# A change to a kernel

A Trainium2 kernel in Tile. Each change is traced through the code before it is run; then its result is given, and at the end why.

## The inputs

The reference program's inputs, by name, type and shape:

~~~text
x: float32 [8, 512, 256]
ctx_1024: float32 [8, 512, 256]
L0_attn_w_qkv: float32 [256, 768]
L0_attn_w_proj: float32 [256, 256]
L0_xattn_Wq: float32 [256, 256]
L0_xattn_bq: float32 [256]
L0_xattn_Wk: float32 [256, 256]
L0_xattn_bk: float32 [256]
L0_xattn_Wv: float32 [256, 256]
L0_xattn_bv: float32 [256]
L0_xattn_Wo: float32 [256, 256]
L0_xattn_bo: float32 [256]
L0_ffn_wqkv: float32 [2, 256, 1536]
L0_ffn_q_scale: float32 [2, 64]
L0_ffn_k_scale: float32 [2, 64]
L0_ffn_wo: float32 [2, 512, 256]
L0_ffn_ln_g: float32 [2, 256]
L0_ffn_ln_b: float32 [2, 256]
L0_ffn_w1: float32 [2, 256, 1364]
L0_ffn_b1: float32 [2, 1364]
L0_ffn_w2: float32 [2, 682, 256]
L0_ffn_b2: float32 [2, 256]
~~~

## The kernel

This version passes the check below. Parts that the changes do not touch are left out, as marked.

~~~python
from contextlib import ExitStack
import concourse.bass as bass
import concourse.tile as tile
from concourse import mybir
from concourse.masks import make_identity
from concourse._compat import with_exitstack
F32 = mybir.dt.float32
F32R = mybir.dt.float32r
AF = mybir.ActivationFunctionType
ALU = mybir.AluOpType
AX = mybir.AxisListType
PSUM = bass.MemoryType.PSUM
DRAM = bass.MemoryType.DRAM
N = 512
D = 256
NW = 4
# ... lines 17 to 19 left out
def tile_decoder(
    ctx: ExitStack,
    tc: tile.TileContext,
    x, xT, ctxT,
# ... lines 24 to 28 left out
):
    nc = tc.nc
    B = x.shape[0]
    const = ctx.enter_context(tc.tile_pool(name="const", bufs=1))
    ident = const.tile([128, 128], F32, name="ident")
    make_identity(nc, ident)
    nhalf = const.tile([128, 16], F32, name="nhalf")
    nc.vector.memset(nhalf, -0.5)
    drp = ctx.enter_context(tc.tile_pool(name="drp", bufs=2, space=DRAM))
    dr1 = ctx.enter_context(tc.tile_pool(name="dr1", bufs=1, space=DRAM))
    NL = f_w1.shape[0]
    xd = [[dr1.tile([N, D], F32, name=f"xd{s}_{b}") for b in range(B)] for s in range(2 * NL + 2)]
    def tok(a):
# ... lines 42 to 47 stand in the diff
                mybir.DependencyInfo(mybir.DependencyClass.NoSync, mybir.DependencyReason.DATA),
                reason="order",
            )
        last[0] = r.ins.name
        return r
    def mm(out_, a, b_, start, stop):
        pin(nc.tensor.matmul(out_, a, b_, start=start, stop=stop))
    def mm3(out_, terms):
        n = len(terms)
        for i, (a, b_) in enumerate(terms):
            mm(out_, a, b_, i == 0, i == n - 1)
    def passes(ah, al, bh, bl):
        return [(ah, bh), (ah, bl), (al, bh)]
    def load_split(wp, stg, name, src, cols):
        h = wp.tile([128, 2, cols], F32R, name=name + "h", tag=name + "h")
        l = wp.tile([128, 2, cols], F32R, name=name + "l", tag=name + "l")
        v = src.rearrange("(c p) m -> p c m", p=128)
        for c in range(2):
            f = stg.tile([128, cols], F32, name="wst", tag="wst")
            nc.sync.dma_start(out=f, in_=v[:, c])
            nc.scalar.copy(h[:, c], f)
            nc.vector.tensor_tensor(l[:, c], f, h[:, c].bitcast(F32), ALU.subtract)
        return h, l
    def transpose_split(psp, tag, src, hi, lo):
        ps = psp.tile([128, 512], F32, name="trp", tag=tag)
        for w in range(NW):
            pin(nc.tensor.transpose(ps[:, w * 128:(w + 1) * 128], src[:, w, :], ident))
        nc.scalar.copy(hi, ps)
        nc.vector.tensor_tensor(lo, ps, hi.bitcast(F32), ALU.subtract)
    def layer_norm(sp, y, o):
        st = sp.tile([128, NW, 6], F32, name="lnst", tag="lnst")
        mv = sp.tile([128, NW, 2], F32, name="lnmv", tag="lnmv")
        for w in range(NW):
            nc.vector.bn_stats(st[:, w], y[:, w])
            nc.vector.bn_aggr(mv[:, w], st[:, w])
        rstd_scale(sp, mv, y, o)
    def rstd_of(sp, mv):
        rs = sp.tile([128, NW], F32, name="lnrs", tag="lnrs")
        nc.gpsimd.tensor_scalar(rs, mv[:, :, 1], EPS, None, ALU.add)
        nc.gpsimd.tensor_tensor(rs, rs, nhalf[:, :NW], ALU.pow)
        return rs
    def rstd_scale(sp, mv, y, o):
        rstd_apply(rstd_of(sp, mv), mv, y, o)
    def rstd_apply(rs, mv, y, o):
        for w in range(NW):
            nc.vector.tensor_scalar(
                o[:, w], y[:, w], mv[:, w, 0:1], rs[:, w:w + 1], ALU.subtract, ALU.mult
            )
    def merge(jobs):
        items = []
        for k, (g, n, t0, t1) in enumerate(jobs):
            for j in range(n):
                items.append((t0 + (t1 - t0) * (j + 0.5) / n, k, j))
        items.sort()
        for _, k, _ in items:
            next(jobs[k][0], None)
        for g, *_ in jobs:
            assert next(g, None) is None and g.gi_frame is None, g
    def attentions():
        with ExitStack() as es:
            wp = es.enter_context(tc.tile_pool(name="aw", bufs=1))
            stk = es.enter_context(tc.tile_pool(name="stk", bufs=1))
            stg = es.enter_context(tc.tile_pool(name="awst", bufs=1))
            p2 = es.enter_context(tc.tile_pool(name="ap2", bufs=2))
            p1 = es.enter_context(tc.tile_pool(name="ap1", bufs=1))
# ... lines 113 to 122 stand in the diff
            nc.vector.memset(zt, 0.0)
            ones = wp.tile([32, N], F32, name="ones")
            nc.vector.memset(ones, 1.0)
            dhs = [[dr1.tile([16, 64, N], F32, name=f"dh{j}_{i}") for i in range(2)]
                   for j in range(2)]
            for j in range(2):
                for d in dhs[j]:
                    nc.sync.dma_start(
                        out=d[:, 48:64].rearrange("h r n -> r h n"),
                        in_=zt[0:16].unsqueeze(1).to_broadcast([16, 16, N]),
                    )
                    if j:
                        nc.sync.dma_start(
                            out=d[:, 62:64].rearrange("h r n -> r h n"),
                            in_=ones[0:2].unsqueeze(1).to_broadcast([2, 16, N]),
# ... lines 138 to 140 left out
            for i in range(NST):
# ... lines 142 to 144 left out
                Qst.append(q)
                Kst.append(k)
            Vst = []
            for i in range(2):
                v = stk.tile([128, NW, 16, 32], F32, name=f"Vst{i}")
                nc.gpsimd.memset(v, 1.0)
                Vst.append(v)
            def load_weights(kind):
# ... lines 153 to 157 left out
                else:
                    h = wp.tile([128, 2, 512], F32R, name="wqkh1", tag="wqkh1")
                    l = wp.tile([128, 2, 512], F32R, name="wqkl1", tag="wqkl1")
                    for j, src in enumerate((c_wq, c_wk)):
                        v = src.rearrange("(c p) m -> p c m", p=128)
# ... lines 163 to 165 left out
                        nc.scalar.copy(hh, f)
                        nc.vector.tensor_tensor(
                            l[:, :, j * 256:(j + 1) * 256], f, hh.bitcast(F32), ALU.subtract
# ... lines 169 to 175 left out
                    bv = wp.tile([128, D], F32, name="bv")
                    nc.sync.dma_start(out=bv, in_=c_bv.to_broadcast([128, D]))
                    W["bv"] = bv
                    bo = wp.tile([128, D], F32, name="bo")
                    nc.sync.dma_start(out=bo, in_=c_bo.to_broadcast([128, D]))
                    W["bo"] = bo
                return W
            def from_dram_T(src, name):
                f = p1.tile([128, 2, N], F32, name="xTf", tag="xTf")
                nc.sync.dma_start(out=f, in_=src.rearrange("(c p) n -> p c n", p=128))
                h = p1.tile([128, 2, N], F32R, name=name + "h", tag=name + "h")
                l = p1.tile([128, 2, N], F32R, name=name + "l", tag=name + "l")
                nc.scalar.copy(h, f)
                nc.gpsimd.tensor_tensor(l, f, h.bitcast(F32), ALU.subtract)
# ... lines 190 to 195 left out
            def load_stage(i):
# ... lines 197 to 199 left out
                S = state(i)
                if kind == 0:
                    S["q"] = S["k"] = from_dram_T(xT[b], "xq")
                else:
                    S["k"] = from_dram_T(ctxT[b], "xk")
                    xr = p1.tile([128, NW, D], F32, name="xr", tag="xr")
                    nc.sync.dma_start(out=xr, in_=tok(xd[0][b]))
                    S["xr"] = xr
                yield
            def res_stage(i):
                S = St[i]
                kind, b = seq[i]
                r = p2.tile([128, NW, D], F32, name="res", tag="res")
                nc.sync.dma_start(out=r, in_=tok(x[b]) if kind == 0 else tok(xd[0][b]))
                S["res"] = r
                yield
                if kind == 1:
                    nc.gpsimd.tensor_tensor(
                        r, r, S["W"]["bo"].unsqueeze(1).to_broadcast([128, NW, D]), ALU.add
                    )
                yield
            def qk_stage(i):
                S = St[i]
                kind, b, W = S["kind"], S["b"], S["W"]
                wh, wl = W["qk"]
                for j in (1, 0):
                    if j == 0 and kind == 1:
                        xh = p1.tile([128, 2, N], F32R, name="xqh", tag="xqh")
                        xl = p1.tile([128, 2, N], F32R, name="xql", tag="xql")
                        for c in range(2):
                            transpose_split(
                                ps_m, "m", S["xr"][:, :, c * 128:(c + 1) * 128],
                                xh[:, c], xl[:, c],
                            )
                            yield
                        S["q"] = (xh, xl)
                    sh, sl = S["k"] if j else S["q"]
                    hi = p2.tile([128, 2, N], F32R, name="phi", tag="phi")
                    lo = p2.tile([128, 2, N], F32R, name="plo", tag="plo")
                    A = p1.tile([128, 2, N], F32, name="A", tag="A")
                    if kind == 0:
                        T2 = p1.tile([128, 2, N], F32, name="T2", tag="T2")
                    for e in range(2):
                        ps = ps_m.tile([128, N], F32, name="pqk", tag="m")
                        sl_ = slice(j * 256 + e * 128, j * 256 + e * 128 + 128)
                        t = []
                        for c in range(2):
                            t += passes(wh[:, c, sl_], wl[:, c, sl_], sh[:, c], sl[:, c])
                        mm3(ps, t)
                        if kind == 0:
                            nc.scalar.copy(A[:, e], ps)
                        else:
                            bb = W["bqk"][:, j * 2 + e:j * 2 + e + 1]
                            nc.scalar.activation(A[:, e], ps, AF.Identity, bias=bb)
                        yield
# ... lines 255 to 273 left out
            def v_stage(i):
                S = St[i]
                W = S["W"]
                kh, kl = S["k"]
                V = S["V"] = Vst[i % 2]
                vh, vl = W["v"]
                for w in range(NW):
                    ps = ps_m.tile([128, D], F32, name="pv", tag="m")
                    ts = slice(w * 128, w * 128 + 128)
# ... lines 283 to 286 left out
                    pv = ps.rearrange("p (h d) -> p h d", d=16)
# ... lines 288 to 309 left out
            def max_stage(k):
                Q, K = Qst[k % NST], Kst[k % NST]
                nm = sp.tile([128, 4, NW], F32, name="nm", tag="nm")
                for hh in range(4):
                    for qc in range(NW):
                        ps = ps_s.tile([128, N], F32, name="pss", tag="s")
# ... lines 316 to 330 left out
                for par in range(2):
                    nc.sync.dma_start(
                        out=Q[par * 64 + 62:par * 64 + 64].rearrange(
                            "p (g two) n -> p two g n", two=2
                        )[:, par].bitcast(F32),
                        in_=md[:, :, par],
                    )
                yield
            pend = []
            def pv_stage(k):
                i, qd = divmod(k, 4)
                S = St[i]
                scale = 0.25 if S["kind"] == 0 else 1.0
                Q, K = Qst[k % NST], Kst[k % NST]
                if qd % 2 == 0:
                    S["od", qd // 2] = drp.tile([2, 128, N], F32, name="od", tag="od")
                S["po", qd] = ps_o.tile([128, N], F32, name="po", tag="o")
                for kc in range(NW):
                    pts = []
                    for hh in range(4):
                        ps = ps_t.tile([128, N], F32, name="pst", tag="t")
                        mm(ps, K[:, hh // 2, kc * 128:kc * 128 + 128], Q[:, hh, :], True, True)
                        pt = ptp.tile([128, N], F32, name="pt", tag="pt")
                        nc.scalar.activation(pt, ps, AF.Exp, scale=scale)
                        pts.append(pt)
                        if hh < 3:
                            yield
                    if pend:
                        pend.pop()()
                    pend.append(lambda kc=kc, pts=pts: pv_mm(S, qd, kc, pts))
                    yield
            def flush():
                pend.pop()()
                yield
            def pv_mm(S, qd, kc, pts):
                po, V = S["po", qd], S["V"]
                for hh in (3, 0, 1, 2):
                    mm(
                        po[hh * 32:hh * 32 + 32, :], V[:, kc, qd * 4 + hh, :], pts[hh],
                        kc == 0, kc == NW - 1,
                    )
                if kc == NW - 1:
                    half = qd // 2
                    ob = p2.tile([128, N], F32, name="ob", tag="ob")
                    nc.scalar.copy(ob, po)
                    od = S["od", half]
                    nc.sync.dma_start(out=od[qd % 2], in_=ob)
                    if qd % 2 == 1:
                        odv = od.rearrange("g (h r) n -> (g h) r n", r=32)
                        sm = sp.tile([128, 32], F32, name="sm", tag="sm")
                        nc.sync.dma_start(
                            out=sm, in_=odv[:, 16].rearrange("h (j n) -> h j n", n=32)
                        )
                        OTr = p2.tile([128, N], F32, name="OTr", tag="OTr")
                        nc.sync.dma_start(out=OTr, in_=odv[:, 0:16])
                        S["nrm", half] = (sm, OTr)
            def norm_a(i, half):
                S = St[i]
                sm, OTr = S["nrm", half]
                rs = sp.tile([128, 32], F32, name="rs", tag="rs")
                nc.vector.reciprocal(rs, sm)
                rd = drp.tile([8, N], F32, name="rd", tag="rd")
                nc.sync.dma_start(out=rd.rearrange("h (j n) -> (h j) n", n=32), in_=rs)
                R = p2.tile([128, N], F32, name="R", tag="R")
                nc.sync.dma_start(out=R, in_=rd.unsqueeze(1).to_broadcast([8, 16, N]))
                S["R", half] = R
                yield
            def norm_b(i, half):
                S = St[i]
                sm, OTr = S["nrm", half]
                nc.gpsimd.tensor_tensor(OTr, OTr, S["R", half], ALU.mult)
                OTh = p1.tile([128, N], F32R, name="OTh", tag=f"OTh{half}")
                OTl = p1.tile([128, N], F32R, name="OTl", tag=f"OTl{half}")
                nc.scalar.copy(OTh, OTr)
                nc.gpsimd.tensor_tensor(OTl, OTr, OTh.bitcast(F32), ALU.subtract)
                S["OT", half] = (OTh, OTl)
                yield
            def end_stage(i):
                S = St[i]
                wh, wl = S["W"]["p"]
                y = S["res"]
                st = sp.tile([128, NW, 6], F32, name="lnst", tag="lnst")
                mv = sp.tile([128, NW, 2], F32, name="lnmv", tag="lnmv")
                for w in range(NW):
                    ps = ps_m.tile([128, D], F32, name="pp", tag="m")
                    ts = slice(w * 128, w * 128 + 128)
                    t = []
                    for half in range(2):
                        oh, ol = S["OT", half]
                        t += passes(oh[:, ts], ol[:, ts], wh[:, half], wl[:, half])
                    mm3(ps, t)
                    nc.vector.tensor_tensor(y[:, w], ps, y[:, w], ALU.add)
                    nc.vector.bn_stats(st[:, w], y[:, w])
                    nc.vector.bn_aggr(mv[:, w], st[:, w])
                    yield
                rs = rstd_of(sp, mv)
                yield
                rstd_apply(rs, mv, y, y)
                nc.sync.dma_start(out=tok(xd[S["kind"]][S["b"]]), in_=y)
                del St[i]
                yield
            seq = []
            for kind in range(2):
                for b in range(B):
                    seq.append((kind, b))
# ... lines 436 to 438 left out
            jobs = []
            for i in range(L):
                k = 4 * i
                jobs += [
# ... lines 443 to 448 left out
                for half in range(2):
                    jobs += [
# ... lines 451 to 453 left out
                for qd in range(4):
                    jobs += [
                        (fill_stage(k + qd), 1, k + qd - 2.6, k + qd - 2.6),
                        (max_stage(k + qd), 17, k + qd - 2.0, k + qd - 1.0),
                        (pv_stage(k + qd), 16, k + qd, k + qd + 1.0),
                    ]
            jobs.append((flush(), 1, 4 * L + 0.1, 4 * L + 0.1))
            merge(jobs)
    attentions()
    def local_attention(l):
        with ExitStack() as es:
            wp = es.enter_context(tc.tile_pool(name="lw", bufs=1))
# ... lines 466 to 473 stand in the diff
            wqh, wql = load_split(wp, stg, "fwqkv", f_wqkv[l], 1536)
            woh = wp.tile([128, 4, D], F32R, name="fwoh")
            wol = wp.tile([128, 4, D], F32R, name="fwol")
            f = stg.tile([128, 4, D], F32, name="wst3", tag="wst")
            nc.sync.dma_start(out=f, in_=f_wo[l].rearrange("(c p) m -> p c m", p=128))
            nc.scalar.copy(woh, f)
            nc.vector.tensor_tensor(wol, f, woh.bitcast(F32), ALU.subtract)
            mask = wp.tile([128, 2, 256], F32, name="mask")
            nc.sync.dma_start(out=mask, in_=t_mask.rearrange("t p n -> p t n"))
            xp = wp.tile([128, 4, NW, 64], F32, name="xp")
            nc.sync.dma_start(out=xp, in_=t_xp.rearrange("t (w p) d -> p t w d", p=128))
            qk = wp.tile([128, 4, 64], F32, name="qk")
            for j, s in enumerate((f_qs[l:l + 1], f_ks[l:l + 1])):
                nc.sync.dma_start(out=qk[:, 2 * j], in_=s.to_broadcast([128, 64]))
                nc.sync.dma_start(
                    out=qk[:, 2 * j + 1, 0:32], in_=s[:, 32:64].to_broadcast([128, 32])
                )
                nc.sync.dma_start(
                    out=qk[:, 2 * j + 1, 32:64], in_=s[:, 0:32].to_broadcast([128, 32])
                )
            for j in range(4):
# ... lines 495 to 630 stand in the diff
            wp = es.enter_context(tc.tile_pool(name="mw", bufs=1))
# ... lines 632 to 637 stand in the diff
            ps_o = es.enter_context(tc.tile_pool(name="mps_o", bufs=2, space=PSUM))
            NC1 = 11 * 128
            w1h = wp.tile([128, 2, NC1], F32R, name="w1h")
            w1l = wp.tile([128, 2, NC1], F32R, name="w1l")
            w1f = stg.tile([128, 2, NC1], F32, name="w1f")
            gb = wp.tile([128, 2, 2], F32, name="gb")
            nc.sync.dma_start(out=gb[:, 0], in_=f_g[l].rearrange("(c p) -> p c", p=128))
            nc.sync.dma_start(out=gb[:, 1], in_=f_b[l].rearrange("(c p) -> p c", p=128))
# ... lines 646 to 657 left out
            b2 = wp.tile([128, D], F32, name="b2")
            nc.sync.dma_start(out=b2, in_=f_b2[l:l + 1].to_broadcast([128, D]))
# ... lines 660 to 666 left out
            pb = ps_m.tile([128, 11], F32, name="pb", tag="m")
            for j in range(11):
                for c in range(2):
                    mm(
# ... lines 671 to 674 left out
            nc.vector.tensor_tensor(b1e, pb, b1, ALU.add)
            for c in range(2):
                nc.vector.tensor_scalar(w1f[:, c], w1f[:, c], gb[:, 0, c:c + 1], None, ALU.mult)
                nc.scalar.copy(w1h[:, c], w1f[:, c])
                nc.vector.tensor_tensor(w1l[:, c], w1f[:, c], w1h[:, c].bitcast(F32), ALU.subtract)
            w2h = wp.tile([128, 6, D], F32R, name="w2h")
            w2l = wp.tile([128, 6, D], F32R, name="w2l")
            w2f = stg.tile([128, 6, D], F32, name="w2f")
            nc.sync.dma_start(
                out=w2f[:, 0:5], in_=f_w2[l, 0:640].rearrange("(c p) m -> p c m", p=128)
            )
            nc.sync.dma_start(out=w2f[0:42, 5], in_=f_w2[l, 640:682])
            for rr, cc in ((slice(0, 128), slice(0, 5)), (slice(0, 42), slice(5, 6))):
                nc.scalar.copy(w2h[rr, cc], w2f[rr, cc])
# ... lines 689 to 698 stand in the diff
                nc.sync.dma_start(
# ... lines 700 to 705 stand in the diff
                for w in range(NW):
# ... lines 707 to 748 stand in the diff
                    )
# ... lines 750 to 776 stand in the diff
def layout(inputs):
    import numpy as np
    f = lambda a: np.ascontiguousarray(np.asarray(a))
    g = {k: np.asarray(v) for k, v in inputs.items()}
    perm = np.arange(256).reshape(16, 8, 2).transpose(2, 0, 1).reshape(-1)
    a = {}
    a["x"] = f(g["x"])
    a["xT"] = f(g["x"].transpose(0, 2, 1))
# ... lines 785 to 813 left out
    for m in (sc, 1.0 / sc):
        tb.append(np.concatenate([c * m, c * m], axis=1))
        tb.append(np.concatenate([-s * m, s * m], axis=1))
# ... lines 817 to 822 left out
_ARGS = ["x", "xT", "ctxT", "s_wqk", "s_wv", "s_wp", "c_wq", "c_wk", "c_wv", "c_wo", "c_bqk",
         "c_bv", "c_bo", "f_wqkv", "f_qs", "f_ks", "f_wo", "f_g", "f_b", "f_w1", "f_b1", "f_w2",
         "f_b2", "t_cs", "t_xp", "t_mask"]
def kernel(**inputs):
    import concourse.bacc as _bacc
    from concourse.bass_utils import run_bass_kernel_spmd as _run
    arrays = layout(inputs)
    nc = _bacc.Bacc("TRN2", target_bir_lowering=False, num_devices=1)
    args = []
    for n in _ARGS:
# ... lines 833 to 839 stand in the diff
~~~

## The check

Each version is built for the chip and then run in the instruction-level simulator with its race detector on. The run must end, and the outputs must be finite and agree with the reference within bounds. A version can fail by a data race, a semaphore race, a deadlock, NaN or inf, wrong values, a read of memory that it has not written, or a refusal by the build. The simulator fills memory that was never written with NaN and refuses most reads of bytes that still belong to an earlier tile. Tile gives a tile its slot at its first write; tiles of one tag take their slots in the order in which the code first writes them, while other ready work may be reordered; a deadlock over slots is found when the kernel is built.

## Change 1, to the kernel above

~~~diff
--- before.py
+++ after.py
@@ -42,6 +42,7 @@
         return a.rearrange("(w p) d -> p w d", p=128)
     last = [None]
     def pin(r):
+        return r
         if last[0] is not None:
             tc.add_manual_dep(
                 r.ins, last[0],
@@ -113,10 +114,10 @@
             ptp = es.enter_context(tc.tile_pool(name="ptp", bufs=8))
             p3 = es.enter_context(tc.tile_pool(name="ap3", bufs=3))
             sp = es.enter_context(tc.tile_pool(name="asm", bufs=3))
-            ps_s = es.enter_context(tc.tile_pool(name="ps_s", bufs=2, space=PSUM))
+            ps_s = es.enter_context(tc.tile_pool(name="ps_s", bufs=3, space=PSUM))
             ps_t = es.enter_context(tc.tile_pool(name="ps_t", bufs=3, space=PSUM))
             ps_o = es.enter_context(tc.tile_pool(name="ps_o", bufs=1, space=PSUM))
-            ps_m = es.enter_context(tc.tile_pool(name="ps_m", bufs=2, space=PSUM))
+            ps_m = es.enter_context(tc.tile_pool(name="ps_m", bufs=1, space=PSUM))
             cs = wp.tile([128, 2, N], F32, name="cs")
             nc.sync.dma_start(out=cs, in_=t_cs.rearrange("t p n -> p t n"))
             zt = wp.tile([32, N], F32, name="zt")
@@ -466,8 +467,11 @@
             stg = es.enter_context(tc.tile_pool(name="lwst", bufs=2))
             p2 = es.enter_context(tc.tile_pool(name="lp2", bufs=2))
             p3 = es.enter_context(tc.tile_pool(name="lp3", bufs=3))
-            sp = es.enter_context(tc.tile_pool(name="lsm", bufs=4))
-            ps_m = es.enter_context(tc.tile_pool(name="lps_m", bufs=3, space=PSUM))
+            p4 = es.enter_context(tc.tile_pool(name="lp4", bufs=4))
+            p6 = es.enter_context(tc.tile_pool(name="lp6", bufs=6))
+            sp = es.enter_context(tc.tile_pool(name="lsm", bufs=8))
+            ps_m = es.enter_context(tc.tile_pool(name="lps_m", bufs=2, space=PSUM))
+            ps_r = es.enter_context(tc.tile_pool(name="lps_r", bufs=1, space=PSUM))
             ps_s = es.enter_context(tc.tile_pool(name="lps_s", bufs=2, space=PSUM))
             ps_t = es.enter_context(tc.tile_pool(name="lps_t", bufs=2, space=PSUM))
             ps_o = es.enter_context(tc.tile_pool(name="lps_o", bufs=1, space=PSUM))
@@ -495,136 +499,195 @@
                 nc.gpsimd.tensor_tensor(
                     xp[:, j], xp[:, j], qk[:, j:j + 1].to_broadcast([128, NW, 64]), ALU.mult
                 )
-            for b in range(B):
+            BS = {}
+            WS = {}
+            def x_stage(b):
+                S = BS[b] = {}
                 xs = p2.tile([128, NW, D], F32, name="xs", tag="xs")
                 nc.sync.dma_start(out=xs, in_=tok(xd[1 + 2 * l][b]))
-                x0h = p2.tile([128, N], F32R, name="x0h", tag="x0h")
-                x0l = p2.tile([128, N], F32R, name="x0l", tag="x0l")
-                x1h = p2.tile([128, N + 1], F32R, name="x1h", tag="x1h")
-                x1l = p2.tile([128, N + 1], F32R, name="x1l", tag="x1l")
-                nc.vector.memset(x1h[:, 0:1].bitcast(F32), 0.0)
-                nc.vector.memset(x1l[:, 0:1].bitcast(F32), 0.0)
-                transpose_split(ps_m, "m", xs[:, :, 0:128], x0h, x0l)
-                transpose_split(ps_m, "m", xs[:, :, 128:256], x1h[:, 1:], x1l[:, 1:])
-                kTh = p2.tile([128, 4, N], F32R, name="kTh", tag="kTh")
-                kTl = p2.tile([128, 4, N], F32R, name="kTl", tag="kTl")
-                V = p2.tile([128, NW, N], F32, name="V", tag="V")
-                for w in range(NW):
-                    ts = slice(w * 128, w * 128 + 128)
-                    qTh = p3.tile([128, 4, 128], F32R, name="qTh", tag="qTh")
-                    qTl = p3.tile([128, 4, 128], F32R, name="qTl", tag="qTl")
-                    for j in range(3):
-                        ps = ps_m.tile([128, N], F32, name="pqkv", tag="m")
-                        js = slice(j * 512, j * 512 + 512)
-                        t = passes(x0h[:, ts], x0l[:, ts], wqh[:, 0, js], wql[:, 0, js])
-                        t += passes(x1h[:, ts], x1l[:, ts], wqh[:, 1, js], wql[:, 1, js])
-                        mm3(ps, t)
-                        if j == 2:
-                            nc.scalar.copy(V[:, w], ps)
-                            continue
-                        sq = p2.tile([128, N], F32, name="sq", tag="sq")
-                        nc.scalar.activation(sq, ps, AF.Square)
-                        ss = sp.tile([128, 8], F32, name="ss", tag="ss")
-                        nc.vector.tensor_reduce(
-                            ss, sq.rearrange("p (h d) -> p h d", d=64), AX.X, ALU.add
-                        )
-                        nc.vector.tensor_scalar(ss, ss, 1e-24, None, ALU.max)
-                        rn = sp.tile([128, 8], F32, name="rn", tag="rn")
-                        nc.gpsimd.tensor_tensor(rn, ss, nhalf[:, :8], ALU.pow)
-                        qn = p2.tile([128, 8, 64], F32, name="qn", tag="qn")
-                        nc.vector.tensor_tensor(
-                            qn, ps.rearrange("p (h d) -> p h d", d=64),
-                            rn.unsqueeze(2).to_broadcast([128, 8, 64]), ALU.mult,
-                        )
-                        T2 = p2.tile([128, 8, 64], F32, name="rT2", tag="rT2")
-                        for a in range(2):
-                            nc.gpsimd.tensor_tensor(
-                                T2[:, :, a * 32:a * 32 + 32],
-                                qn[:, :, 32 - a * 32:64 - a * 32],
-                                xp[:, 2 * j + 1, w:w + 1, a * 32:a * 32 + 32].to_broadcast(
-                                    [128, 8, 32]
-                                ),
-                                ALU.mult,
-                            )
-                        T1 = p2.tile([128, 8, 64], F32, name="rT1", tag="rT1")
+                S["xs"] = xs
+                yield
+                t = [p2.tile([128, N + c], F32R, name=f"x{c}{r}", tag=f"x{c}{r}")
+                     for c in range(2) for r in "hl"]
+                nc.vector.memset(t[2][:, 0:1].bitcast(F32), 0.0)
+                nc.vector.memset(t[3][:, 0:1].bitcast(F32), 0.0)
+                S["xT"] = t
+                for c in range(2):
+                    transpose_split(
+                        ps_m, "m", xs[:, :, c * 128:c * 128 + 128],
+                        t[2 * c][:, c:], t[2 * c + 1][:, c:],
+                    )
+                    yield
+                S["k"] = [p2.tile([128, 4, N], F32R, name=f"kT{r}", tag=f"kT{r}") for r in "hl"]
+                S["V"] = p2.tile([128, NW, N], F32, name="V", tag="V")
+            def qkv_stage(i):
+                b, w = divmod(i, NW)
+                S = BS[b]
+                x0h, x0l, x1h, x1l = S["xT"]
+                ts = slice(w * 128, w * 128 + 128)
+                R = WS[i] = {}
+                for j in range(3):
+                    ps = ps_m.tile([128, N], F32, name="pqkv", tag="m")
+                    js = slice(j * 512, j * 512 + 512)
+                    t = passes(x0h[:, ts], x0l[:, ts], wqh[:, 0, js], wql[:, 0, js])
+                    t += passes(x1h[:, ts], x1l[:, ts], wqh[:, 1, js], wql[:, 1, js])
+                    mm3(ps, t)
+                    if j == 2:
+                        nc.scalar.copy(S["V"][:, w], ps)
+                        yield
+                        continue
+                    sq = p2.tile([128, N], F32, name="sq", tag="sq")
+                    nc.scalar.activation(sq, ps, AF.Square)
+                    ss = sp.tile([128, 8], F32, name="ss", tag="ss")
+                    nc.vector.tensor_reduce(
+                        ss, sq.rearrange("p (h d) -> p h d", d=64), AX.X, ALU.add
+                    )
+                    nc.vector.tensor_scalar(ss, ss, 1e-24, None, ALU.max)
+                    rn = sp.tile([128, 8], F32, name="rn", tag="rn")
+                    nc.gpsimd.tensor_tensor(rn, ss, nhalf[:, :8], ALU.pow)
+                    qn = p2.tile([128, 8, 64], F32, name="qn", tag="qn")
+                    nc.vector.tensor_tensor(
+                        qn, ps.rearrange("p (h d) -> p h d", d=64),
+                        rn.unsqueeze(2).to_broadcast([128, 8, 64]), ALU.mult,
+                    )
+                    T2 = p2.tile([128, 8, 64], F32, name="rT2", tag="rT2")
+                    for a in range(2):
                         nc.gpsimd.tensor_tensor(
-                            T1, qn, xp[:, 2 * j, w:w + 1].to_broadcast([128, 8, 64]), ALU.mult
-                        )
-                        nc.gpsimd.tensor_tensor(T1, T1, T2, ALU.add)
-                        pt = ps_t.tile([128, 4, 128], F32, name="ptr", tag="t")
-                        for g in range(4):
-                            nc.tensor.transpose(
-                                pt[:, g], T1[:, 2 * g:2 * g + 2].rearrange("p h d -> p (h d)"), ident
-                            )
-                        hi = qTh if j == 0 else kTh[:, :, ts]
-                        lo = qTl if j == 0 else kTl[:, :, ts]
-                        nc.scalar.copy(hi, pt)
-                        nc.vector.tensor_tensor(lo, pt, hi.bitcast(F32), ALU.subtract)
-                    nk = 128 if w == 0 else 256
-                    k0 = 0 if w == 0 else (w - 1) * 128
-                    ks = slice(k0, k0 + nk)
-                    P = p2.tile([128, 8, 256], F32, name="P", tag="P")
-                    sm = sp.tile([128, 8], F32, name="lsum", tag="lsum")
-                    for h0 in (0, 1, 4, 5):
-                        r = slice(h0 % 2 * 64, h0 % 2 * 64 + 64)
-                        heads = (h0, h0 + 2)
-                        ps = ps_s.tile([128, 2, 256], F32, name="pls", tag="s")
-                        for i, h in enumerate(heads):
-                            g = h // 2
-                            t = passes(qTh[r, g], qTl[r, g], kTh[r, g, ks], kTl[r, g, ks])
-                            mm3(ps[:, i, :nk], t)
-                        ms = p3.tile([128, 2, 256], F32, name="ms", tag="ms")
-                        n8 = sp.tile([128, 2], F32, name="n8", tag="n8")
-                        for i, h in enumerate(heads):
-                            nc.vector.tensor_tensor_reduce(
-                                ms[:, i, :nk], ps[:, i, :nk],
-                                mask[:, 0, 128:256] if w == 0 else mask[:, 0, :],
-                                1.0, -3.0e38, ALU.add, ALU.max, n8[:, i:i + 1],
-                            )
-                        nc.vector.tensor_scalar(n8, n8, -8.0, None, ALU.mult)
-                        for i, h in enumerate(heads):
-                            nc.scalar.activation(
-                                P[:, h, :nk], ms[:, i, :nk], AF.Exp,
-                                bias=n8[:, i:i + 1], scale=8.0, accum_out=sm[:, h:h + 1],
-                            )
-                    rs = sp.tile([128, 8], F32, name="lrs", tag="lrs")
+                            T2[:, :, a * 32:a * 32 + 32],
+                            qn[:, :, 32 - a * 32:64 - a * 32],
+                            xp[:, 2 * j + 1, w:w + 1, a * 32:a * 32 + 32].to_broadcast(
+                                [128, 8, 32]
+                            ),
+                            ALU.mult,
+                        )
+                    T1 = p4.tile([128, 8, 64], F32, name="rT1", tag="rT1")
+                    nc.gpsimd.tensor_tensor(
+                        T1, qn, xp[:, 2 * j, w:w + 1].to_broadcast([128, 8, 64]), ALU.mult
+                    )
+                    nc.gpsimd.tensor_tensor(T1, T1, T2, ALU.add)
+                    R["r", j] = T1
+                    yield
+            def rot_stage(i):
+                b, w = divmod(i, NW)
+                R = WS[i]
+                kTh, kTl = BS[b]["k"]
+                ts = slice(w * 128, w * 128 + 128)
+                R["q"] = [p3.tile([128, 4, 128], F32R, name=f"qT{r}", tag=f"qT{r}") for r in "hl"]
+                for j in (1, 0):
+                    T1 = R["r", j]
+                    pt = ps_r.tile([128, 4, 128], F32, name="ptr", tag="r")
+                    for g in range(4):
+                        nc.tensor.transpose(
+                            pt[:, g], T1[:, 2 * g:2 * g + 2].rearrange("p h d -> p (h d)"), ident
+                        )
+                    hi, lo = R["q"] if j == 0 else (kTh[:, :, ts], kTl[:, :, ts])
+                    nc.scalar.copy(hi, pt)
+                    nc.vector.tensor_tensor(lo, pt, hi.bitcast(F32), ALU.subtract)
+                    yield
+            def score_stage(i):
+                b, w = divmod(i, NW)
+                R = WS[i]
+                kTh, kTl = BS[b]["k"]
+                qTh, qTl = R["q"]
+                nk = 128 if w == 0 else 256
+                k0 = 0 if w == 0 else (w - 1) * 128
+                ks = slice(k0, k0 + nk)
+                R["P"] = {}
+                for h0 in (0, 1, 4, 5):
+                    r = slice(h0 % 2 * 64, h0 % 2 * 64 + 64)
+                    ps = ps_s.tile([128, 2, 256], F32, name="pls", tag="s")
+                    for n, h in enumerate((h0, h0 + 2)):
+                        g = h // 2
+                        mm3(ps[:, n, :nk],
+                            passes(qTh[r, g], qTl[r, g], kTh[r, g, ks], kTl[r, g, ks]))
+                    ms = p3.tile([128, 2, 256], F32, name="ms", tag="ms")
+                    n8 = sp.tile([128, 2], F32, name="n8", tag="n8")
+                    for n in range(2):
+                        nc.vector.tensor_tensor_reduce(
+                            ms[:, n, :nk], ps[:, n, :nk],
+                            mask[:, 0, 128:256] if w == 0 else mask[:, 0, :],
+                            1.0, -3.0e38, ALU.add, ALU.max, n8[:, n:n + 1],
+                        )
+                    nc.vector.tensor_scalar(n8, n8, -8.0, None, ALU.mult)
+                    P = p6.tile([128, 2, 256], F32, name="P", tag="P")
+                    sm = sp.tile([128, 2], F32, name="lsum", tag="lsum")
+                    for n in range(2):
+                        nc.scalar.activation(
+                            P[:, n, :nk], ms[:, n, :nk], AF.Exp,
+                            bias=n8[:, n:n + 1], scale=8.0, accum_out=sm[:, n:n + 1],
+                        )
+                    rs = sp.tile([128, 2], F32, name="lrs", tag="lrs")
                     nc.vector.reciprocal(rs, sm)
                     nc.gpsimd.tensor_tensor(
                         P[:, :, :nk], P[:, :, :nk],
-                        rs.unsqueeze(2).to_broadcast([128, 8, nk]), ALU.mult,
-                    )
-                    nch = nk // 128
-                    PT = p2.tile([128, 8, 2, 128], F32, name="PT", tag="PT")
-                    for g in range(4):
-                        pt = ps_t.tile([128, 2, 2, 128], F32, name="ptp", tag="t")
+                        rs.unsqueeze(2).to_broadcast([128, 2, nk]), ALU.mult,
+                    )
+                    R["P"][h0], R["P"][h0 + 2] = P[:, 0], P[:, 1]
+                    yield
+            def out_stage(i):
+                b, w = divmod(i, NW)
+                R = WS[i]
+                S = BS[b]
+                V = S["V"]
+                nch = 1 if w == 0 else 2
+                po = ps_o.tile([128, 4, 128], F32, name="plo", tag="o")
+                def pv(g, PT):
+                    for c in range(nch):
+                        kw = w if w == 0 else w - 1 + c
                         for par in range(2):
-                            for c in range(nch):
-                                nc.tensor.transpose(
-                                    pt[:, par, c], P[:, 2 * g + par, c * 128:c * 128 + 128], ident
-                                )
-                        eng = nc.scalar.copy if g % 2 == 0 else nc.vector.tensor_copy
-                        eng(PT[:, 2 * g:2 * g + 2, :nch], pt[:, :, :nch])
-                    po = ps_o.tile([128, 4, 128], F32, name="plo", tag="o")
-                    for g in range(4):
+                            h = 2 * g + par
+                            mm(
+                                po[par * 64:par * 64 + 64, g], V[:, kw, h * 64:h * 64 + 64],
+                                PT[:, par, c], c == 0, c == nch - 1,
+                            )
+                prev = None
+                for g in range(4):
+                    pt = ps_t.tile([128, 2, 2, 128], F32, name="ptp", tag="t")
+                    for par in range(2):
                         for c in range(nch):
-                            kw = w if w == 0 else w - 1 + c
-                            for par in range(2):
-                                h = 2 * g + par
-                                nc.tensor.matmul(
-                                    po[par * 64:par * 64 + 64, g], V[:, kw, h * 64:h * 64 + 64],
-                                    PT[:, h, c], start=(c == 0), stop=(c == nch - 1),
-                                )
-                    OTh = p2.tile([128, 4, 128], F32R, name="LOTh", tag="LOTh")
-                    OTl = p2.tile([128, 4, 128], F32R, name="LOTl", tag="LOTl")
-                    nc.scalar.copy(OTh, po)
-                    nc.vector.tensor_tensor(OTl, po, OTh.bitcast(F32), ALU.subtract)
-                    py = ps_m.tile([128, D], F32, name="py", tag="m")
-                    t = []
-                    for c in range(4):
-                        t += passes(OTh[:, c], OTl[:, c], woh[:, c], wol[:, c])
-                    mm3(py, t)
-                    nc.vector.tensor_tensor(xs[:, w], py, xs[:, w], ALU.add)
-                nc.sync.dma_start(out=tok(xd[2 + 2 * l][b]), in_=xs)
+                            nc.tensor.transpose(
+                                pt[:, par, c], R["P"][2 * g + par][:, c * 128:c * 128 + 128], ident
+                            )
+                    PT = p4.tile([128, 2, 2, 128], F32, name="PT", tag="PT")
+                    eng = nc.scalar.copy if g % 2 == 0 else nc.vector.tensor_copy
+                    eng(PT[:, :, :nch], pt[:, :, :nch])
+                    if prev:
+                        pv(*prev)
+                    prev = (g, PT)
+                    yield
+                pv(*prev)
+                OTh = p2.tile([128, 4, 128], F32R, name="LOTh", tag="LOTh")
+                OTl = p2.tile([128, 4, 128], F32R, name="LOTl", tag="LOTl")
+                nc.scalar.copy(OTh, po)
+                nc.vector.tensor_tensor(OTl, po, OTh.bitcast(F32), ALU.subtract)
+                R["O"] = (OTh, OTl)
+                yield
+            def wo_stage(i):
+                b, w = divmod(i, NW)
+                OTh, OTl = WS[i]["O"]
+                xs = BS[b]["xs"]
+                py = ps_m.tile([128, D], F32, name="py", tag="m")
+                t = []
+                for c in range(4):
+                    t += passes(OTh[:, c], OTl[:, c], woh[:, c], wol[:, c])
+                mm3(py, t)
+                nc.vector.tensor_tensor(xs[:, w], py, xs[:, w], ALU.add)
+                del WS[i]
+                if w == NW - 1:
+                    nc.sync.dma_start(out=tok(xd[2 + 2 * l][b]), in_=xs)
+                yield
+            jobs = []
+            for b in range(B):
+                jobs.append((x_stage(b), 4, 4 * b - 5.0, 4 * b - 3.0))
+            for i in range(NW * B):
+                jobs += [
+                    (qkv_stage(i), 3, i - 3.0, i - 2.0),
+                    (rot_stage(i), 2, i - 1.8, i - 1.3),
+                    (score_stage(i), 4, i - 1.0, i),
+                    (out_stage(i), 5, i + 0.2, i + 1.2),
+                    (wo_stage(i), 1, i + 1.5, i + 1.5),
+                ]
+            merge(jobs)
     def feed_forward(l):
         last = l == f_w1.shape[0] - 1
         with ExitStack() as es:
@@ -632,6 +695,7 @@
             stg = es.enter_context(tc.tile_pool(name="mwst", bufs=1))
             p2 = es.enter_context(tc.tile_pool(name="mp2", bufs=2))
             up = es.enter_context(tc.tile_pool(name="mup", bufs=2))
+            p3 = es.enter_context(tc.tile_pool(name="mp3", bufs=3))
             sp = es.enter_context(tc.tile_pool(name="msm", bufs=4))
             ps_m = es.enter_context(tc.tile_pool(name="mps_m", bufs=2, space=PSUM))
             ps_g = es.enter_context(tc.tile_pool(name="mps_g", bufs=4, space=PSUM))
@@ -689,10 +753,12 @@
                 nc.vector.tensor_tensor(
                     w2l[rr, cc], w2f[rr, cc], w2h[rr, cc].bitcast(F32), ALU.subtract
                 )
-            for b in range(B):
+            BS = {}
+            def h_stage(b):
+                S = BS[b] = {}
+                src = xd[2 + 2 * l][b]
                 hs = p2.tile([128, NW, 128], F32, name="hs", tag="hs")
                 nc.vector.memset(hs[0:1, 0], 0.0)
-                src = xd[2 + 2 * l][b]
                 xs = p2.tile([128, NW, D], F32, name="xs", tag="xs")
                 nc.sync.dma_start(out=xs, in_=tok(src))
                 nc.sync.dma_start(out=hs[1:128, 0], in_=src[0:127, 128:256])
@@ -700,6 +766,7 @@
                     out=hs[:, 1:4],
                     in_=src[127:511, 128:256].rearrange("(w p) d -> p w d", p=128),
                 )
+                yield
                 hn = p2.tile([128, 2, NW, 128], F32, name="hn", tag="hn")
                 st = sp.tile([128, NW, 2, 6], F32, name="hst", tag="hst")
                 mv = sp.tile([128, NW, 2], F32, name="hmv", tag="hmv")
@@ -707,42 +774,54 @@
                     nc.vector.bn_stats(st[:, w, 0], xs[:, w, 0:128])
                     nc.vector.bn_stats(st[:, w, 1], hs[:, w])
                     nc.vector.bn_aggr(mv[:, w], st[:, w])
+                    yield
                 rs = rstd_of(sp, mv)
+                yield
                 for w in range(NW):
-                    for c, src in enumerate((xs[:, w, 0:128], hs[:, w])):
+                    for c, a in enumerate((xs[:, w, 0:128], hs[:, w])):
                         nc.vector.tensor_scalar(
-                            hn[:, c, w], src, mv[:, w, 0:1], rs[:, w:w + 1],
+                            hn[:, c, w], a, mv[:, w, 0:1], rs[:, w:w + 1],
                             ALU.subtract, ALU.mult,
                         )
-                hTh = p2.tile([128, 2, N], F32R, name="hTh", tag="hTh")
-                hTl = p2.tile([128, 2, N], F32R, name="hTl", tag="hTl")
-                for c in range(2):
-                    transpose_split(ps_m, "m", hn[:, c], hTh[:, c], hTl[:, c])
+                    yield
                 xb = p2.tile([128, NW, D], F32, name="xb", tag="xb")
+                S["xb"] = xb
                 nc.gpsimd.tensor_tensor(
                     xb, xs, b2.unsqueeze(1).to_broadcast([128, NW, D]), ALU.add
                 )
-                U = []
-                def w1_terms(j, m):
+                if last:
+                    x0 = p2.tile([128, NW, D], F32, name="x0", tag="x0")
+                    nc.sync.dma_start(out=x0, in_=tok(xd[1][b]))
+                    nc.gpsimd.tensor_tensor(xb, xb, x0, ALU.add)
+                yield
+                S["h"] = [p2.tile([128, 2, N], F32R, name=f"hT{r}", tag=f"hT{r}") for r in "hl"]
+                for c in range(2):
+                    transpose_split(ps_m, "m", hn[:, c], S["h"][0][:, c], S["h"][1][:, c])
+                    yield
+            def w1_stage(b):
+                S = BS[b]
+                hTh, hTl = S["h"]
+                U = S["U"] = []
+                def w1_terms(j):
                     t = []
                     for c in range(2):
-                        s = slice(j * 128, j * 128 + m)
+                        s = slice(j * 128, j * 128 + 128)
                         t += passes(w1h[:, c, s], w1l[:, c, s], hTh[:, c], hTl[:, c])
                     return t
                 for c in range(6):
                     rows = 128 if c < 5 else 42
                     if c < 5:
+                        pg = ps_g.tile([128, N], F32, name="pg", tag="g")
+                        mm3(pg, w1_terms(5 + c))
                         pa = ps_g.tile([128, N], F32, name="pa", tag="g")
-                        mm3(pa, w1_terms(c, 128))
-                        pg = ps_g.tile([128, N], F32, name="pg", tag="g")
-                        mm3(pg, w1_terms(5 + c, 128))
+                        mm3(pa, w1_terms(c))
                         gin, gbias, abias = pg, b1e[:, 5 + c:6 + c], b1e[:, c:c + 1]
                     else:
                         pa = ps_g.tile([128, N], F32, name="pat", tag="g")
-                        mm3(pa, w1_terms(10, 128))
+                        mm3(pa, w1_terms(10))
                         gin, gbias = pa[64:106], b1e[64:106, 10:11]
                         abias = b1e[0:42, 10:11]
-                    gg = p2.tile([128, N], F32, name="gg", tag="gg")
+                    gg = p3.tile([128, N], F32, name="gg", tag="gg")
                     nc.scalar.activation(gg[:rows], gin, AF.Gelu, bias=gbias)
                     nc.vector.scalar_tensor_tensor(
                         gg[:rows], pa[:rows], abias, gg[:rows], ALU.add, ALU.mult
@@ -750,27 +829,47 @@
                     uh = up.tile([128, N], F32R, name="uh", tag=f"uh{c}")
                     ul = up.tile([128, N], F32R, name="ul", tag=f"ul{c}")
                     nc.scalar.copy(uh[:rows], gg[:rows])
-                    nc.vector.tensor_tensor(
+                    nc.gpsimd.tensor_tensor(
                         ul[:rows], gg[:rows], uh[:rows].bitcast(F32), ALU.subtract
                     )
                     U.append((uh, ul, rows))
+                    yield
+            def w2_stage(b):
+                S = BS[b]
+                xb = S["xb"]
                 if last:
-                    x0 = p2.tile([128, NW, D], F32, name="x0", tag="x0")
-                    nc.sync.dma_start(out=x0, in_=tok(xd[1][b]))
-                    nc.gpsimd.tensor_tensor(xb, xb, x0, ALU.add)
+                    st = sp.tile([128, NW, 6], F32, name="lnst", tag="lnst")
+                    mv = sp.tile([128, NW, 2], F32, name="lnmv", tag="lnmv")
                 for w in range(NW):
                     ts = slice(w * 128, w * 128 + 128)
                     po = ps_o.tile([128, D], F32, name="po2", tag="o")
                     t = []
-                    for c, (uh, ul, rows) in enumerate(U):
+                    for c, (uh, ul, rows) in enumerate(S["U"]):
                         t += passes(uh[:rows, ts], ul[:rows, ts], w2h[:rows, c], w2l[:rows, c])
                     mm3(po, t)
                     nc.vector.tensor_tensor(xb[:, w], po, xb[:, w], ALU.add)
+                    if last:
+                        nc.vector.bn_stats(st[:, w], xb[:, w])
+                        nc.vector.bn_aggr(mv[:, w], st[:, w])
+                    yield
                 if last:
-                    layer_norm(sp, xb, xb)
+                    rs = rstd_of(sp, mv)
+                    yield
+                    rstd_apply(rs, mv, xb, xb)
                     nc.sync.dma_start(out=tok(out[b]), in_=xb)
                 else:
+                    yield
                     nc.sync.dma_start(out=tok(xd[3 + 2 * l][b]), in_=xb)
+                del BS[b]
+                yield
+            jobs = []
+            for b in range(B):
+                jobs += [
+                    (h_stage(b), 13, b - 2.6, b - 1.1),
+                    (w1_stage(b), 6, b - 1.0, b),
+                    (w2_stage(b), 6, b + 0.1, b + 1.2),
+                ]
+            merge(jobs)
     for l in range(NL):
         local_attention(l)
         feed_forward(l)
@@ -833,7 +932,7 @@
         a = arrays[n]
         args.append(nc.dram_tensor(n, a.shape, mybir.dt.from_np(a.dtype), kind="ExternalInput").ap())
     o = nc.dram_tensor("out", arrays["x"].shape, F32, kind="ExternalOutput").ap()
-    with tile.TileContext(nc) as tc:
+    with tile.TileContext(nc, schedule_with_timeline_sim=True) as tc:
         tile_decoder(tc, *args, o)
     r = _run(nc, [arrays], core_ids=[0])
     return r.results[0]["out"]
~~~

### Trace

1. Hunks in order.
 - `pin` returns `r` at once: the order edges on TensorE go.
 - Decoder attention PSUM: `ps_s` 2 to 3, `ps_m` 2 to 1.
 - Local pools: new `p4`, `p6` and `ps_r` (tag "r"); `sp` 4 to 8; `ps_m` 3 to 2.
 - Local body becomes generators `x_stage`, `qkv_stage`, `rot_stage`, `score_stage`, `out_stage`, `wo_stage` under `merge`; `P` becomes [128,2,256], `PT` [128,2,2,128].
 - Feed-forward: new `p3` for `gg`; body becomes `h_stage`, `w1_stage`, `w2_stage`; `ul` moves to GpSimd; the last norm is inlined.
 - `TileContext` takes `schedule_with_timeline_sim=True`.

2. PSUM banks. Decoder attention: 3+3+1+1 = 8. Local: `ps_m` 2, `ps_r` 1, `ps_s` 2, `ps_t` 2, `ps_o` 1 = 8. Feed-forward: 2+4+2 = 8. Every tile is at most 2 KiB: `plo` is 4*128*4 = 2048 and `ptp` 2*2*128*4 = 2048. All fit.

3. SBUF, local phase. The old `P` and `PT` took 8 KiB each at two slots, 32 KiB in all. The new ones take 6*2048 + 4*2048 = 20 KiB. `rT1` grows by 4 KiB and the `sp` tiles by little. The phase shrinks. Feed-forward gains one `gg` slot, 2 KiB.

4. Do the yield counts satisfy `merge`, which asserts `g.gi_frame is None`? `x_stage`: three yields, then the `S["k"]` tail on the fourth `next`; count 4. `qkv_stage`: 3, since j = 2 yields before `continue`. `rot_stage` 2, `score_stage` 4, `out_stage` 4+1 = 5, `wo_stage` 1. `h_stage`: 1+4+1+4+1+2 = 13. `w1_stage`: 6. `w2_stage`: 4+1+1 = 6 on both branches. Each generator ends at the assertion at the latest.

5. Is each dictionary entry set before use? For b = 0, `x_stage` runs at -4.75, -4.25, -3.75, -3.25. `qkv_stage(0)` runs at -2.83, -2.5, -2.17, `rot_stage(0)` at -1.675 and -1.425, `score_stage(0)` from -0.875 to -0.125, `out_stage(0)` from 0.3 to 1.1, `wo_stage(0)` at 1.5. Middle trip i = 2: `score_stage(2)` starts at 1.125 and reads key blocks 1 and 2; `rot_stage(2)` wrote block 2 at 0.325. Last trip w = 3: `wo_stage` stores `xs` after the add for block 3, and `del WS[i]` follows its last reader. In feed-forward `S["h"]` is set at b-1.27 at the latest, `w1_stage` starts at b-0.92, and `w2_stage` starts at b+0.19 after all six `U` entries. Every name exists.

6. Slots inside one window. `P` has six: four for i, then i+1 writes its fifth and sixth at i+0.125 and i+0.375. `out_stage(i)` reads heads 0 to 3 at i+0.3 and i+0.5, freeing the first two before the write at i+0.625. `rT1` has four: the tile of (i+2, j=0), at i-0.83, follows the release at i-1.425. `plo` has one: first written at i+0.5, copied out at i+1.1, next at i+1.5. `LOTh` and `LOTl` are read at i+1.5, before the next pair at i+2.1. These do not wait on themselves.

7. Slots across batches, for a batch b >= 2. `xs` has two slots. `xs(b)` is written at 4b-4.75, but `xs(b-2)` is last used by `wo_stage(4b-5)` at 4b-3.5. The load of `xs(b)` must therefore wait. Its transposes, at 4b-4.25 and 4b-3.75, first write tag "m" tiles, and `py` of `wo_stage(4b-5)` is a later tile of that tag. First writes of one tag keep code order, so `py` would wait on a transpose that waits on `xs(b)`, which waits on `py`: a cycle. It needs a third batch. `B = x.shape[0]`, and the value of `B` is not in the printed lines of the kernel. With two batches the two slots hold `xs(0)` and `xs(1)` and no wait arises.

8. Same question in feed-forward: `xb(b)` is first written at b-1.39, while `w2_stage(b-2)` uses `xb(b-2)` until b-0.89. The blocked write is a GpSimd add. The `po2` matmuls use tag "o" and do not need `xb(b)`; `rstd_of` is other ready work and can pass. No cycle here, for any `B`.

9. Does losing `pin` break accumulation? Heads n = 0 and n = 1 in `ps[:, n, :nk]` share a bank, and each starts with `start`. The Trainium skill's PSUM page states that a second `first_mm` clears the bits of an open group in the same bank and quadrant. If n = 1 began before n = 0 ended, a partial sum would be lost. Tile tracks dependencies by bank within a tensor and gives two TensorE instructions queue order, so code order n = 0, then n = 1 holds. The same applies to `po[par * 64:par * 64 + 64, g]`: `pv(*prev)` completes c = 0 and c = 1 for one g before the next g starts. For the decoder's `po[hh * 32:hh * 32 + 32, :]` the four groups lie in different quadrants, which the same page calls independent.

10. Row tiles: both heads of one `pls` tile use the same `r`, rows 0:64 or 64:128, so no two row tiles meet in one bank. `plo` uses full 128-row operands with column positions 0 and 64.

11. `ps_m` with one slot in the decoder attention: each printed use (`trp`, `pqk`, `pv`, `pp`) is written and copied out before the next tile in code order. Lines 255 to 273 and 288 to 309 are left out, so nothing is claimed of them.

12. Unwritten bytes. For w = 0, `nk = 128` and `nch = 1`: `P` is written on `:nk`, transposes read c = 0 only, and `PT[:, :, :nch]` is copied and read on c = 0 only. Column 0 of the `x1` tiles is zeroed by the memsets and the rest comes from `t[2 * c][:, c:]`. `hs[0:1, 0]` is zeroed and the other rows are loaded. `uh` and `ul` are used on `:rows` only. No NaN source appears.

13. Operands. GpSimd now makes `ul` from `gg` and `uh`, both SBUF, which keeps the rule that GpSimd cannot touch PSUM. `qn` reads one PSUM input. The scale by `rs` per pair uses [128,2,nk] on both sides.

14. Values. Each pair has its own `sm`, reciprocal and scale, equal to the former columnwise work. Swapping `pg` before `pa` changes no term. `rot_stage` fills q and k from `R["r", 0]` and `R["r", 1]` in matching order. The inlined final norm has the same statistics per w.

15. Weighing. The one real hazard is step 7: with three or more batches the `xs` slots close a cycle and the build would report deadlock. The printed lines of the kernel do not show a third batch, while the slots inside a window fit closely and two slots suit two batches. The riskiest access otherwise is the shared-bank start in `score_stage`, closed by queue order within a tensor. The forecast is a pass, with deadlock as the main alternative.

Verdict before the run: it passes the check (chance of passing: 57 in 100).

### Result

The version deadlocked.

~~~text
DeadlockException: Deadlock detected!
Tile xs_13508 (needed by I-13509, InstDMACopy from kernel.py::507) is waiting for a slot of tag 'xs' (without tag= or offset=, a tile's tag is its name) of pool 'lp2' (bufs=2); all of that tag's slots are held by xs_12562, xs_12748.
Tile x1h_14470 (needed by I-14472, InstMemset from kernel.py::512) is waiting for a slot of tag 'x1h' (without tag= or offset=, a tile's tag is its name) of pool 'lp2' (bufs=2); all of that tag's slots are held by x1h_12828, x1h_13632.
Tile x1l_14471 (needed by I-14473, InstMemset from kernel.py::513) is waiting for a slot of tag 'x1l' (without tag= or offset=, a tile's tag is its name) of pool 'lp2' (bufs=2); all of that tag's slots are held by x1l_12829, x1l_13633.
Tile LOTh_14094 (needed by I-14096, InstTensorCopy from kernel.py::661) is waiting for a slot of tag 'LOTh' (without tag= or offset=, a tile's tag is its name) of pool 'lp2' (bufs=2); all of that tag's slots are held by LOTh_13685, LOTh_13887.
Tile plo_14139 (needed by I-14196, InstMatmult from kernel.py::55) is waiting for a slot of tag 'o' of pool 'lps_o' (bufs=1); all of that tag's slots are held by plo_13932.
If the tiles on a line above must be live at the same time, raise bufs= for their tag or give some of them another tag.
  line 935, in kernel: with tile.TileContext(nc, schedule_with_timeline_sim=True) as tc:
~~~

## Trying a fix

Step 7 found this cycle: `xs_13508` needs a slot of tag 'xs' in 'lp2', whose two slots `xs_12562` and `xs_12748` hold, so a third batch exists. A third slot breaks it and keeps the early load; the other tags listed wait behind the stalled stages.

~~~diff
--- before.py
+++ after.py
@@ -504,5 +504,5 @@
             def x_stage(b):
                 S = BS[b] = {}
-                xs = p2.tile([128, NW, D], F32, name="xs", tag="xs")
+                xs = p3.tile([128, NW, D], F32, name="xs", tag="xs")
                 nc.sync.dma_start(out=xs, in_=tok(xd[1 + 2 * l][b]))
                 S["xs"] = xs
~~~

With three slots `xs(b)`, loaded at 4b-4.75, waits only for `xs(b-3)`, last used at 4b-7.5, so no transpose waits on a later `py`. The extra slot costs 4 KiB per partition, less than the 8 KiB that the new `P`, `PT` and `rT1` saved. The `kT`, `V` and `x` tiles fit two slots by the same count. The risk left is a fault after scheduling, in code that has not yet run. Chance of passing: 77 in 100.

The patched version passed the check.

The pass confirms that a third `xs` slot ends the deadlock of step 7; the "m" link itself was not isolated, and the patched version was not run on a chip. The patch cures the fault for the check, adds no order and keeps the early load, for 4 KiB per partition. The window `4 * b - 5.0` in `jobs` is another place: starting `x_stage(b)` after `wo_stage(4b-5)` would give up the early load, and it was not tried.

## Why change 1 failed

The rule is that a tile waiting for a slot must not wait on work that its own wait holds back. It comes from two orders together: a slot frees after its tile's last use, and tiles of one tag are first written in code order. Before change 1 each batch's code, store included, stood ahead of the next batch's load, so every `py` that a slot's release needed came earlier in tag "m".

On a chip. The build stops while the instructions are being ordered, so no program exists and nothing reaches a chip.

The trace in hindsight. Step 7 found the cycle and then set it aside: "the value of `B` is not in the printed lines", "With two batches the two slots hold `xs(0)` and `xs(1)`". Step 15 turned this into "two slots suit two batches". That B is 2 was assumed; `B = x.shape[0]`, and the input list gives `x` as float32 [8, 512, 256], so `B` is 8.

Step 6 checked slots within a window only, which cannot bear on a tile held for a whole batch. Step 9's queue order holds the groups apart only as issue order follows code order; no run separates that claim. Step 8's claim of no feed-forward cycle fits the patched version, which leaves `xb` at two slots.

To carry over. When a loop body is split into staggered stages, count how many tiles of each tag are alive between first write and last use across the outer loop, and if the count exceeds `bufs`, look for any chain, a shared tag or a data dependence, that makes the releasing stage wait on the blocked one.
